# A change to a kernel

A Trainium2 kernel in raw Bass. Each change is traced through the code before it is run; then its result is given, and at the end why.

## The inputs

From the reference program:

~~~python
kernel_name = 'mk_prb_d2_jaxref_r4_9a1ab1'
~~~

The reference program's inputs, by name, type and shape:

~~~text
L0_attn_x: float32 [4, 1024, 256]
L0_attn_Wq: float32 [256, 256]
L0_attn_Wk: float32 [256, 256]
L0_attn_Wv: float32 [256, 256]
L0_ffn_Wr: float32 [256, 8]
L0_ffn_br: float32 [8]
L0_ffn_W1: float32 [8, 256, 1024]
L0_ffn_b1: float32 [8, 1024]
L0_ffn_W2: float32 [8, 1024, 256]
L0_ffn_b2: float32 [8, 256]
L1_attn_W_qkv: float32 [256, 768]
L1_attn_W_out: float32 [256, 256]
L1_ffn_W_r: float32 [256, 256]
L1_ffn_W_k: float32 [256, 256]
L1_ffn_W_v: float32 [256, 256]
L1_ffn_mu_r: float32 [256]
L1_ffn_mu_k: float32 [256]
~~~

## The kernel

This version passes the check below. Parts that the changes do not touch are left out, as marked.

~~~python
from contextlib import ExitStack
import concourse.bass as bass
from concourse import mybir
F32 = mybir.dt.float32
F32R = mybir.dt.float32r
BF16 = mybir.dt.bfloat16
I32 = mybir.dt.int32
U32 = mybir.dt.uint32
ALU = mybir.AluOpType
ACT = mybir.ActivationFunctionType
X = mybir.AxisListType.X
ds = bass.ds
P = 128
EPS = 1e-5
MASKED = -1e30
def hold(eng, semaphore, value, passed):
    eng.wait_ge(semaphore, value)
    eng.sem_inc(passed, 1)
class Shapes:
    def __init__(self, x, W1):
        self.B, self.T, self.D = x.shape
        self.E, _, self.H = W1.shape
        self.N = self.B * self.T
        self.DC = self.D // P
        self.HC = self.H // P
        self.BT = self.T // P
        self.NT = self.N // P
# ... lines 28 to 33 left out
    def sb(name, shape, dt=F32):
        return ctx.enter_context(nc.sbuf_tensor(name, shape, dt))
    s.x_acc = sb("x_acc", [P, s.NT * s.D])
    s.ident = sb("ident", [P, P])
# ... lines 38 to 41 left out
    s.eps = sb("eps", [P, 1])
    s.ps = ctx.enter_context(nc.psum_tensor("ps", [P, 8, 512], F32))
def norm_route_attend(nc, s, x, Wq, Wk, Wv, Wr, br, b1, xn_rows, dispatched):
    B, BT, NT, D, DC, E, K, T, M, MT = s.B, s.BT, s.NT, s.D, s.DC, s.E, s.K, s.T, s.M, s.MT
    ps = s.ps
    with ExitStack() as ctx:
        def sb(name, shape, dt=F32):
            return ctx.enter_context(nc.sbuf_tensor(name, shape, dt))
        def sem(name):
            return ctx.enter_context(nc.semaphore(name))
        xnT = sb("xnT", [P, DC, s.N])
        xn = sb("xn", [P, 2, BT, D])
        xh, xl = sb("xh", [P, DC, T], F32R), sb("xl", [P, DC, T], F32R)
# ... lines 55 to 61 stand in the diff
        ident_b, above = sb("ident_b", [P, P], BF16), sb("above", [P, P], BF16)
        w3 = sb("w3", [P, 3, DC, D])
# ... lines 64 to 72 stand in the diff
        col = sb("col", [P, 8, NT])
        expert_row = sb("expert_row", [P, 6, E])
        expert_int = sb("expert_int", [P, E], I32)
        rank8, tile_no = sb("rank8", [P, E]), sb("tile_no", [P, MT + 1])
        cmp = sb("cmp", [P, MT + 1, E - 1])
        cnt = sb("cnt", [P, MT + 1])
        xrow, slot_now = sb("xrow", [P, 4, D]), sb("slot_now", [P, 4, K], U32)
        x_loaded = [sem(f"x_loaded{b}") for b in range(B)]
        w_loaded, small_loaded = sem("w_loaded"), sem("small_loaded")
        const_ready, zero_ready, zero_filled = sem("const_ready"), sem("zero_ready"), sem("zero_filled")
        wh_ready, wl_ready = sem("wh_ready"), sem("wl_ready")
        b1_turned, b1_ready = sem("b1_turned"), sem("b1_ready")
        stats_done, mv_done, std_done, rstd_done, xn_ready = (sem(n) for n in (
            "stats_done", "mv_done", "std_done", "rstd_done", "xn_ready"))
        xn_stored = [sem(f"xn_stored{u}") for u in range(2)]
        turned, xnT_ready, lgT_mm, lgT_ready, lg_turned, lg_ready = (sem(n) for n in (
            "turned", "xnT_ready", "lgT_mm", "lgT_ready", "lg_turned", "lg_ready"))
        step, passed = sem("step"), sem("passed")
        centered, exp_done, picked, counted, routed = (sem(n) for n in (
# ... lines 92 to 94 left out
        scattered = [sem(f"scattered{u}") for u in range(4)]
        xh_ready, xl_ready, proj_mm, proj_hi, proj_lo = (sem(n) for n in (
            "xh_ready", "xl_ready", "proj_mm", "proj_hi", "proj_lo"))
        score_mm, max_done, prob_ready, prob_turned, pT_hi, pT_lo, pv_mm, inv_done, attended = (sem(n) for n in (
# ... lines 99 to 104 stand in the diff
        def _(sp):
            xv = x.rearrange("b (i p) d -> b p i d", p=P)
            for b in range(B):
                sp.dma_start(s.x_acc[:, b * BT * D:(b + 1) * BT * D].rearrange("p (i d) -> p i d", d=D),
                             xv[b]).then_inc(x_loaded[b], 16)
                if b == 0:
                    sp.dma_start(wr[:, :, :], Wr.rearrange("(c p) e -> p c e", p=P)).then_inc(small_loaded, 16)
                    sp.dma_start(brc[:, :], br.rearrange("(e a) -> e a", a=1)).then_inc(small_loaded, 16)
                    sp.dma_start(b1r[:, :], b1.rearrange("e (c p) -> (e c) p", p=P)).then_inc(small_loaded, 16)
                    for n, w in enumerate((Wq, Wk, Wv)):
                        sp.dma_start(w3[:, n], w.rearrange("(c p) e -> p c e", p=P)).then_inc(w_loaded, 16)
            sp.wait_ge(zero_ready, 1)
# ... lines 117 to 130 stand in the diff
                load_rows(u, u)
            with sp.Fori(1, NT // 4) as g:
                for u in range(4):
                    sp.wait_ge(scattered[u], 16 * K * g)
                    load_rows(4 * g + u, u)
        @block.gpsimd
        def _(pool):
            pool.memset(zero[:, :], 0.0).then_inc(zero_ready, 1)
            pool.memset(s.ident[:, :], 0.0).then_inc(const_ready, 1)
            pool.memset(ident_b[:, :], 0.0).then_inc(const_ready, 1)
            pool.memset(above[:, :], 0.0).then_inc(const_ready, 1)
            pool.memset(earlier[:, :], 1.0).then_inc(const_ready, 1)
            pool.memset(ones[:, :], 1.0).then_inc(const_ready, 1)
            pool.memset(s.eps[:, :], EPS).then_inc(const_ready, 1)
# ... lines 145 to 156 left out
            pool.wait_ge(routed, 1)
            pool.wait_ge(zero_filled, 16)
            def scatter(t, u, turn):
                if turn is not None:
                    hold(pool, scattered[u], 16 * K * turn, passed)
                pool.tensor_copy(slot_now[:, u, :], s.slots[:, ds(K * t, K)]).then_inc(slot_staged, 1)
# ... lines 163 to 172 left out
            for u in range(4):
                pool.wait_ge(scattered[u], 16 * K * (NT // 4))
        @block.tensor
        def _(pe):
# ... lines 177 to 215 stand in the diff
                    if n < 2 * DC * 2:
                        w, m, half = n // 4, n // 2 % 2, n % 2
                        for c in range(DC):
                            mm = three(bank, wh[:, w, c, m * P:(m + 1) * P], wl[:, w, c, m * P:(m + 1) * P],
                                       xh[:, c, half * 512:(half + 1) * 512], xl[:, c, half * 512:(half + 1) * 512],
                                       c == 0, c == DC - 1)
                    else:
                        for j in range(2):
                            i = 2 * (n - 8) + j
                            for c in range(DC):
                                mm = three(bank[:, j * D:(j + 1) * D], xh[:, c, i * P:(i + 1) * P],
# ... lines 227 to 239 stand in the diff
                                       c == 0, False)
# ... lines 241 to 295 stand in the diff
                                       ACT.Copy, scale=D ** -0.5 if n < 4 else 1.0).then_inc(proj_hi, 1)
                    else:
# ... lines 298 to 350 stand in the diff
                op.then_inc(step, 1)
                dve.wait_ge(step, steps[0])
            def per_tile(a):
# ... lines 354 to 359 stand in the diff
            V.tensor_tensor(R[0], lg, per_tile(col[:, 0, :]), ALU.subtract).then_inc(centered, 1)
            dve.wait_ge(exp_done, 1)
            then(V.tensor_reduce(col[:, 1, :], R[1], X, ALU.add))
            then(V.reciprocal(col[:, 2, :], col[:, 1, :]))
            then(V.tensor_tensor(R[2], R[1], per_tile(col[:, 2, :]), ALU.mult))
            def pick(p, best, one_hot, scratch, key):
                then(V.tensor_reduce(best, p, X, ALU.max))
                then(V.tensor_tensor(scratch, p, per_tile(best), ALU.is_equal))
# ... lines 368 to 383 stand in the diff
                op = V.tensor_tensor_scan(R[5][:, :, e], col[:, 0, :], total[:, :, e], 0.0, ALU.mult, ALU.add)
            then(op)
            then(V.tensor_tensor(R[7], R[5], total, ALU.subtract))
            then(V.tensor_scalar(expert_int[:, :], R[5][:, NT - 1, :], float(M - 1), None, ALU.add))
# ... lines 388 to 398 left out
            for k in range(K):
                then(V.tensor_tensor(R[0], R[7], R[3 + k], ALU.mult))
                then(V.tensor_reduce(col[:, 1, :], R[0], X, ALU.add))
                then(V.tensor_copy(sv[:, :, k], col[:, 1, :]))
            then(V.tensor_tensor(cmp[:, :, :], tile_no[:, :].unsqueeze(2).to_broadcast([P, MT + 1, E - 1]),
# ... lines 404 to 449 stand in the diff
    NQ = HC // 2
    ps = s.ps
    with ExitStack() as ctx:
        def sb(name, shape, dt=F32):
            return ctx.enter_context(nc.sbuf_tensor(name, shape, dt))
# ... lines 455 to 464 left out
        b2all = sb("b2all", [P, E * D])
        b2_loaded, passed = sem("b2_loaded"), sem("passed")
# ... lines 467 to 470 left out
        w1_hi, w1_lo, w2_hi, w2_lo = sem("w1_hi"), sem("w1_lo"), sem("w2_hi"), sem("w2_lo")
# ... lines 472 to 485 left out
        def first(g):
            return isinstance(g, int) and g == 0
        def expert_of(eng, g, u):
            return eng.value_load(s.tile_expert[0:1, ds(2 * g + u, 1)], min_val=0, max_val=E - 1)
# ... lines 490 to 496 stand in the diff
                j = 2 * g + u
                e = expert_of(sp, g, u)
                if not first(g):
                    sp.wait_ge(rows_turned, j - 1)
                sp.dma_start(rows[:, u], dispatched[ds(j * M, M), :].rearrange("(s p) d -> p s d", p=P)
                             ).then_inc(rows_loaded[u], 16)
                if not first(g):
                    sp.wait_ge(w1_lo, NQ * (j - 1))
                sp.dma_start(w1raw[:, u], w1v[e]).then_inc(w1_loaded[u], 16)
# ... lines 506 to 511 stand in the diff
            def split(g, u, q):
                pool.tensor_copy(w2h[:, u, 2 * q:2 * q + 2, :], w2raw[:, u, 2 * q:2 * q + 2, :]).then_inc(w2_hi, 1)
            def store(g, u):
                j = 2 * g + u
                hold(pool, y_done, j + 1, passed)
                pool.dma_start(expert_out[ds(j * M, M), :].rearrange("(s p) d -> p s d", p=P), y[:, u]
# ... lines 518 to 521 left out
            def body(g, u):
                if not is_last(g, u):
                    ng, nu = following(g, u)
                    hold(pool, w2_loaded[nu], 16 * ng + 16, passed)
                    if not (isinstance(g, int) and 2 * g + u == 0):
                        hold(pool, down_mm, 2 * g + u, passed)
                    for q in range(NQ):
                        split(ng, nu, q)
                store(g, u)
# ... lines 531 to 534 left out
        def _(pe):
            def three(out, ah, al, bh, bl, start, stop):
                pe.matmul(out, ah, bh, start=start, stop=False, skip_group_check=True)
                pe.matmul(out, ah, bl, start=False, stop=False, skip_group_check=True)
                return pe.matmul(out, al, bh, start=False, stop=stop, skip_group_check=True)
            def turn_rows(g, u):
                pe.wait_ge(rows_loaded[u], 16 * g + 16)
                for c in range(DC):
                    for part in range(MS):
                        mm = pe.transpose(ps[:, 6, c * M + part * P:c * M + (part + 1) * P],
                                          rows[:, u, part, c * P:(c + 1) * P], s.ident[:, :])
                mm.then_inc(rows_turned, 1)
            turn_rows(0, 0)
# ... lines 548 to 555 stand in the diff
                            mm = three(ps[:, q, (k % 2) * M:(k % 2 + 1) * M], w1h[:, u, c, ws], w1l[:, u, c, ws],
                                       xTh[:, c, :], xTl[:, c, :], c == 0, c == DC - 1)
# ... lines 558 to 569 stand in the diff
                        mm = three(ps[:, bank, 0:D], hh[:, k, rs], hl[:, k, rs], w2h[:, u, k, :], w2l[:, u, k, :],
                                   k == 0, k == HC - 1)
                mm.then_inc(down_mm, 1)
            tiles(pe, body)
# ... lines 574 to 581 stand in the diff
                act.activation(xTh[:, :, :], ps[:, 6, :].rearrange("p (c m) -> p c m", c=DC), ACT.Copy
                               ).then_inc(xT_hi, 1)
            turned_hi(0, 0)
            act.wait_ge(w1_loaded[0], 16)
            for q in range(NQ):
                split(0, 0, q)
            def body(g, u):
                j = 2 * g + u
                e = expert_of(act, g, u)
                ng, nu = following(g, u)
                for q in range(NQ):
                    act.wait_ge(up_mm, NQ * j + q + 1)
                    for k in (2 * q, 2 * q + 1):
                        op = act.activation(h32[:, k, :], ps[:, q, (k % 2) * M:(k % 2 + 1) * M], ACT.Relu,
                                            bias=s.b1T[:, ds(e * HC + k, 1)])
                    op.then_inc(relu_done, 1)
                    act.wait_ge(relu_done, NQ * j + q + 1)
                    act.activation(hh[:, 2 * q:2 * q + 2, :], h32[:, 2 * q:2 * q + 2, :], ACT.Copy).then_inc(h_hi, 1)
                    if not is_last(g, u):
                        if q == 0:
                            act.wait_ge(w1_loaded[nu], 16 * ng + 16)
                        split(ng, nu, q)
                if not is_last(g, u):
                    turned_hi(ng, nu)
            tiles(act, body)
        @block.vector
        def _(dve):
# ... lines 609 to 616 stand in the diff
                at = (slice(None), u, slice(2 * q, 2 * q + 2), slice(None))
                V.tensor_tensor(w2l[at], w2raw[at], w2h[at].bitcast(F32), ALU.subtract).then_inc(w2_lo, 1)
            def turned_lo(g, u):
                dve.wait_ge(xT_hi, 2 * g + u + 1)
                V.tensor_tensor(xTl[:, :, :], ps[:, 6, :].rearrange("p (c m) -> p c m", c=DC),
                                xTh[:, :, :].bitcast(F32), ALU.subtract).then_inc(xT_lo, 1)
# ... lines 623 to 627 left out
            dve.wait_ge(b2_loaded, 16)
            def body(g, u):
                j = 2 * g + u
                e = expert_of(dve, g, u)
                ng, nu = following(g, u)
                for q in range(NQ):
                    dve.wait_ge(h_hi, NQ * j + q + 1)
                    at = (slice(None), slice(2 * q, 2 * q + 2), slice(None))
                    V.tensor_tensor(hl[at], h32[at], hh[at].bitcast(F32), ALU.subtract).then_inc(h_lo, 1)
                    if not is_last(g, u):
                        split1(ng, nu, q)
                        split2(ng, nu, q)
                if not is_last(g, u):
                    turned_lo(ng, nu)
                dve.wait_ge(down_mm, j + 1)
                if not first(g):
                    dve.wait_ge(y_stored[u], 16 * g)
                for part in range(MS):
                    op = V.tensor_tensor(y[:, u, part, :], ps[:, 4 + part, 0:D], b2all[:, ds(e * D, D)], ALU.add)
                op.then_inc(y_done, 1)
            tiles(dve, body)
def combine_and_layer1(nc, s, expert_out, W_qkv, W_out, W_r, W_k, W_v, mu_r, mu_k, rope_cos, rope_sin, out):
    B, BT, D, DC, T, K = s.B, s.BT, s.D, s.DC, s.T, s.K
# ... lines 651 to 654 left out
    HB = T // 2
    ps = s.ps
    with ExitStack() as ctx:
        def sb(name, shape, dt=F32):
            return ctx.enter_context(nc.sbuf_tensor(name, shape, dt))
# ... lines 660 to 662 left out
        stats, mv = sb("stats1", [P, BT, 6]), sb("mv1", [P, BT, 2])
        std, rstd, shift = sb("std1", [P, BT]), sb("rstd1", [P, BT]), sb("shift1", [P, BT])
        xn = sb("xn1", [P, BT, D])
        xnT = sb("xnT1", [P, DC, T + 1])
# ... lines 667 to 676 left out
        wraw, wT = sb("wraw", [P, 3, DC, D]), sb("wT", [P, 3, DC, D])
# ... lines 678 to 680 left out
        loaded, const_ready, weights_turned, weights_ready, passed = (sem(n) for n in (
# ... lines 682 to 684 left out
        stats_done, mv_done, std_done, rstd_done, shift_done, xn_ready = (sem(n) for n in (
            "stats_done1", "mv_done1", "std_done1", "rstd_done1", "shift_done1", "xn_ready1"))
        turned, xnT_ready, step_ready, mixed = sem("turned1"), sem("xnT_ready1"), sem("step_ready"), sem("mixed")
        qkv_mm, qkv_out, rotated, straight_done, summed, clipped, exp_done, feat_done = (sem(n) for n in (
# ... lines 689 to 694 left out
        def x_tile(t, n=1):
            return s.x_acc[:, ds(t * D, n * D)]
        def pair_of_tiles(bank):
            return bank.rearrange("p (j d) -> p j d", j=2)
        def sequences(eng, body):
            with eng.Fori(0, B - 1) as b:
                body(b, False)
            body(B - 1, True)
        block = ctx.enter_context(nc.Block())
        @block.sync
        def _(sp):
            def feature_rows(w):
                return w.rearrange("(c p) e -> p c e", p=P)
            sp.dma_start(wqkv[:, :, :], feature_rows(W_qkv)).then_inc(loaded, 16)
            sp.dma_start(wout[:, :, :], feature_rows(W_out)).then_inc(loaded, 16)
            for n, w in enumerate((W_r, W_k, W_v)):
                sp.dma_start(wraw[:, n], feature_rows(w)).then_inc(loaded, 16)
# ... lines 712 to 715 left out
            sp.dma_start(cos[:, :, :], rope_cos.rearrange("(i p) f -> p i f", p=P)).then_inc(loaded, 16)
            sp.dma_start(sin[:, :, :], rope_sin.rearrange("(i p) f -> p i f", p=P)).then_inc(loaded, 16)
            with sp.Fori(0, B) as b:
                sp.wait_ge(final, NG * b + NG)
                sp.dma_start(out.rearrange("b (i p) d -> b p i d", p=P)[b],
                             x_tile(b * BT, BT).rearrange("p (i d) -> p i d", d=D)).then_inc(stored, 16)
            sp.wait_ge(stored, 16 * B)
        @block.gpsimd
        def _(pool):
            pool.memset(same_head[:, :], 1.0).then_inc(const_ready, 1)
            pool.memset(xnT[:, :, 0:1], 0.0).then_inc(const_ready, 1)
# ... lines 727 to 734 left out
            def gather(b):
                for i in range(BT):
# ... lines 737 to 739 left out
                    pool.tensor_copy(slot_now[:, u, :], s.slots[:, ds(K * t, K)]).then_inc(slot_staged, 1)
# ... lines 741 to 746 left out
            def body(b, last):
                hold(pool, xnT_ready, 4 * b + 4, passed)
                pool.tensor_tensor(step_T[:, :, :], xnT[:, :, 1:T + 1], xnT[:, :, 0:T], ALU.subtract
                                   ).then_inc(step_ready, 1)
                for n in range(NG):
                    hold(pool, qkv_out, NG * b + n + 1, passed)
                    src = qk[:, n % 2].rearrange("p j (h f) -> p j h f", f=HD)
                    dst = rot[:, n % 2].rearrange("p j (h f) -> p j h f", f=HD)
                    for half in range(2):
                        to = slice(half * HD // 2, (half + 1) * HD // 2)
                        fro = slice((1 - half) * HD // 2, (2 - half) * HD // 2)
                        table = sin[:, 2 * n:2 * n + 2, to].unsqueeze(2).to_broadcast([P, 2, 2 * D // HD, HD // 2])
                        op = pool.tensor_tensor(dst[:, :, :, to], src[:, :, :, fro], table, ALU.mult)
                    op.then_inc(rotated, 1)
                if not last:
                    gather(b + 1)
                for n in range(NG):
                    hold(pool, out_added, NG * b + n + 1 + NG, passed)
                    pool.tensor_tensor(x_tile(b * BT + 2 * n, 2), x_tile(b * BT + 2 * n, 2),
                                       gate[:, 2 * n:2 * n + 2, :].rearrange("p j d -> p (j d)"), ALU.add
                                       ).then_inc(final, 1)
# ... lines 768 to 779 left out
            def turn(b):
                hold(pe, xn_ready, b + 1, passed)
                for q in range(4):
                    c, half = q // 2, q % 2
                    for i in range(4):
                        mm = pe.transpose(ps[:, q, i * P:(i + 1) * P], xn[:, half * 4 + i, c * P:(c + 1) * P],
                                          s.ident[:, :])
                    mm.then_inc(turned, 1)
# ... lines 788 to 1031 left out
def kernel(**inputs):
# ... lines 1033 to 1036 left out
    _, T, D = inputs["L0_attn_x"].shape
# ... lines 1038 to 1047 left out
~~~

## The check

Each version is built for the chip and then run in the instruction-level simulator with its race detector on. The run must end, and the outputs must be finite and agree with the reference within bounds. A version can fail by a data race, a semaphore race, a deadlock, NaN or inf, wrong values, a read of memory that it has not written, or a refusal by the build. The simulator fills memory that was never written with NaN and refuses most reads of bytes that still belong to an earlier tile.

## Change 1, to the kernel above

~~~diff
--- before.py
+++ after.py
@@ -55,7 +55,6 @@
         qkh, qkl = sb("qkh", [P, 2, DC, T], F32R), sb("qkl", [P, 2, DC, T], F32R)
         vh, vl = sb("vh", [P, BT, D], F32R), sb("vl", [P, BT, D], F32R)
         wh, wl = sb("wh", [P, 3, DC, D], F32R), sb("wl", [P, 3, DC, D], F32R)
-        wraw = xh[:, :, :].rearrange("p c t -> p (c t)")[:, 0:3 * DC * D].bitcast(F32)
         prob = sb("prob", [P, 2, T])
         pTh, pTl = sb("pTh", [P, 2, BT, P], F32R), sb("pTl", [P, 2, BT, P], F32R)
         row_sum, row_inv, neg_max = sb("row_sum", [P, BT]), sb("row_inv", [P, BT]), sb("neg_max", [P, BT])
@@ -64,9 +63,9 @@
         earlier, ones = sb("earlier", [P, P]), sb("ones", [P, P])
         zero = sb("zero", [P, D])
         wr, brc = sb("wr", [P, DC, E]), sb("brc", [E, 1])
-        lgT = sb("lgT", [E, T])
-        stats, mv = sb("stats", [P, BT, 6]), sb("mv", [P, BT, 2])
-        std, rstd = sb("std", [P, BT]), sb("rstd", [P, BT])
+        lgT = sb("lgT", [E, 2, T])
+        stats, mv = sb("stats", [P, NT, 6]), sb("mv", [P, NT, 2])
+        std, rstd = sb("std", [P, NT]), sb("rstd", [P, NT])
         b1r = sb("b1r", [E * s.HC, P])
         logits = sb("logits", [P, NT * E])
         R = [prob[:, n // 4, (n % 4) * NT * E:(n % 4 + 1) * NT * E].rearrange("p (t e) -> p t e", e=E) for n in range(8)]
@@ -99,6 +98,11 @@
             "score_mm", "max_done", "prob_ready", "prob_turned", "pT_hi", "pT_lo", "pv_mm", "inv_done", "attended"))
         def x_tile(t):
             return s.x_acc[:, ds(t * D, D)]
+        def sequences(eng, body):
+            with eng.Fori(0, B - 1) as b:
+                body(b, False)
+            body(B - 1, True)
+        ORDER = (7, 6, 5, 4, 3, 2, 1, 0)
         NPROJ = 2 * DC * (T // 512) + BT // 2
         block = ctx.enter_context(nc.Block())
         @block.sync
@@ -117,14 +121,12 @@
             nz = MT * M // P
             sp.dma_start(dispatched.rearrange("(p n) d -> p n d", p=P),
                          zero[:, :].unsqueeze(1).to_broadcast([P, nz, D])).then_inc(zero_filled, 16)
-            for u in range(2):
-                sp.sem_inc(xn_stored[u], 16)
             for b in range(B):
                 sp.wait_ge(xn_ready, b + 1)
                 sp.dma_start(xn_rows.rearrange("(b i p) d -> b p i d", b=B, p=P)[b], xn[:, b % 2]
                              ).then_inc(xn_stored[b % 2], 16)
             for u in range(2):
-                sp.wait_ge(xn_stored[u], 16 + 16 * (B // 2))
+                sp.wait_ge(xn_stored[u], 16 * (B // 2))
             def load_rows(t, u):
                 sp.dma_start(xrow[:, u], xn_rows[ds(t * P, P), :]).then_inc(row_loaded[u], 16)
             for u in range(4):
@@ -177,39 +179,47 @@
             pe.wait_ge(const_ready, 12)
             pe.wait_ge(small_loaded, 48)
             pe.transpose(ps[:, 7, 0:E * s.HC], b1r[:, :], s.ident[0:E * s.HC, 0:E * s.HC]).then_inc(b1_turned, 1)
-            with pe.Fori(0, B // 2) as g:
-                for u in range(2):
-                    b = 2 * g + u
-                    pe.wait_ge(xn_ready, b + 1)
-                    for q in range(4):
-                        c, half = q // 2, q % 2
-                        for i in range(4):
-                            mm = pe.transpose(ps[:, q, i * P:(i + 1) * P],
-                                              xn[:, u, half * 4 + i, c * P:(c + 1) * P], s.ident[:, :])
-                        mm.then_inc(turned, 1)
-                    pe.wait_ge(xnT_ready, 4 * b + 4)
-                    for half in range(2):
-                        for c in range(DC):
-                            mm = pe.matmul(ps[0:E, 4 + half, :], wr[:, c, :], xnT[:, c, ds(b * T + half * 512, 512)],
-                                           start=(c == 0), stop=(c == DC - 1))
-                    mm.then_inc(lgT_mm, 1)
-                    hold(pe, lgT_ready, b + 1, passed)
-                    for i in range(BT):
-                        mm = pe.transpose(ps[:, 6, i * E:(i + 1) * E], lgT[:, i * P:(i + 1) * P], s.ident[0:E, 0:E])
-                    mm.then_inc(lg_turned, 1)
-            pe.wait_ge(picked, 1)
-            pe.wait_ge(b1_ready, 1)
-            pe.matmul(ps[:, 7, 0:NT * E], earlier[:, :], R[6], start=True, stop=True)
-            pe.matmul(ps[:, 6, 0:NT * E], ones[:, :], R[6], start=True, stop=True).then_inc(counted, 1)
+            def turn_tokens(b):
+                pe.wait_ge(xn_ready, b + 1)
+                for q in range(4):
+                    c, half = q // 2, q % 2
+                    if b > 0:
+                        pe.wait_ge(xnT_ready, 4 * b - 3 + q)
+                    for i in range(4):
+                        mm = pe.transpose(ps[:, q, i * P:(i + 1) * P],
+                                          xn[:, b % 2, half * 4 + i, c * P:(c + 1) * P], s.ident[:, :])
+                    mm.then_inc(turned, 1)
+            def route(b):
+                pe.wait_ge(xnT_ready, 4 * b + 4)
+                if b > 0:
+                    pe.wait_ge(lgT_ready, b)
+                for half in range(2):
+                    for c in range(DC):
+                        at = b * T + half * 512
+                        mm = pe.matmul(ps[0:E, 4 + half, :], wr[:, c, :], xnT[:, c, at:at + 512],
+                                       start=(c == 0), stop=(c == DC - 1))
+                mm.then_inc(lgT_mm, 1)
+            def turn_logits(b):
+                pe.wait_ge(lgT_ready, b + 1)
+                if b > 0:
+                    pe.wait_ge(lg_ready, b)
+                for i in range(BT):
+                    mm = pe.transpose(ps[:, 6, i * E:(i + 1) * E], lgT[:, b % 2, i * P:(i + 1) * P],
+                                      s.ident[0:E, 0:E])
+                mm.then_inc(lg_turned, 1)
+            for n in range(B + 2):
+                if n < B:
+                    turn_tokens(n)
+                if 0 < n <= B:
+                    route(n - 1)
+                if n > 1:
+                    turn_logits(n - 2)
             def three(out, ah, al, bh, bl, start, stop):
                 pe.matmul(out, ah, bh, start=start, stop=False, skip_group_check=True)
                 pe.matmul(out, ah, bl, start=False, stop=False, skip_group_check=True)
                 return pe.matmul(out, al, bh, start=False, stop=stop, skip_group_check=True)
-            pe.wait_ge(wl_ready, 1)
-            pe.wait_ge(routed, 1)
-            with pe.Fori(0, B) as b:
-                pe.wait_ge(xl_ready, b + 1)
-                for n in range(NPROJ):
+            def project(b, results):
+                for n in results:
                     if n >= 4:
                         pe.wait_ge(proj_lo, NPROJ * b + n - 3)
                     bank = ps[:, n % 4, :]
@@ -227,13 +237,22 @@
                                            xl[:, c, i * P:(i + 1) * P], wh[:, 2, c, :], wl[:, 2, c, :],
                                            c == 0, c == DC - 1)
                     mm.then_inc(proj_mm, 1)
-                def scores(i):
-                    if i == 0:
-                        pe.wait_ge(proj_lo, NPROJ * b + NPROJ)
+            pe.wait_ge(wl_ready, 1)
+            pe.wait_ge(xl_ready, 1)
+            project(0, range(NPROJ))
+            pe.wait_ge(picked, 1)
+            pe.matmul(ps[:, 7, 0:NT * E], earlier[:, :], R[6], start=True, stop=True)
+            pe.matmul(ps[:, 6, 0:NT * E], ones[:, :], R[6], start=True, stop=True).then_inc(counted, 1)
+            pe.wait_ge(routed, 1)
+            def attend(b, last):
+                def scores(a):
+                    i = ORDER[a]
+                    if a < 2:
+                        pe.wait_ge(proj_lo, NPROJ * b + 10 + 2 * a)
                     L = (i + 1) * P
                     for h in range((L + 511) // 512):
                         w = min(512, L - 512 * h)
-                        bank = ps[:, 2 * (i % 2) + h, 0:w]
+                        bank = ps[:, 2 * (a % 2) + h, 0:w]
                         for c in range(DC):
                             qs, ks = slice(i * P, i * P + P), slice(512 * h, 512 * h + w)
                             mm = three(bank, qkh[:, 0, c, qs], qkl[:, 0, c, qs], qkh[:, 1, c, ks], qkl[:, 1, c, ks],
@@ -241,55 +260,72 @@
                     mm = pe.matmul(bank[:, w - P:w], ident_b[:, :], above[:, :], start=False, stop=True,
                                    skip_group_check=True)
                     mm.then_inc(score_mm, 1)
-                def turn(i):
-                    pe.wait_ge(prob_ready, BT * b + i + 1)
-                    if i > 0:
-                        pe.wait_ge(pT_lo, BT * b + i)
+                def turn(a):
+                    pe.wait_ge(prob_ready, BT * b + a + 1)
+                    if a > 0:
+                        pe.wait_ge(pT_lo, BT * b + a)
+                    for j in range(ORDER[a] + 1):
+                        mm = pe.transpose(ps[:, 4 + j // 4, (j % 4) * P:(j % 4 + 1) * P],
+                                          prob[:, a % 2, j * P:(j + 1) * P], s.ident[:, :])
+                    mm.then_inc(prob_turned, 1)
+                def values(a):
+                    i = ORDER[a]
+                    pe.wait_ge(pT_lo, BT * b + a + 1)
+                    pe.wait_ge(attended, BT * b + a + 1)
                     for j in range(i + 1):
-                        mm = pe.transpose(ps[:, 4 + j // 4, (j % 4) * P:(j % 4 + 1) * P],
-                                          prob[:, i % 2, j * P:(j + 1) * P], s.ident[:, :])
-                    mm.then_inc(prob_turned, 1)
-                def values(i):
-                    pe.wait_ge(pT_lo, BT * b + i + 1)
-                    pe.wait_ge(attended, BT * b + i + 1)
-                    for j in range(i + 1):
-                        mm = three(ps[:, 6 + i % 2, 0:D], pTh[:, i % 2, j], pTl[:, i % 2, j], vh[:, j, :], vl[:, j, :],
+                        mm = three(ps[:, 6 + a % 2, 0:D], pTh[:, a % 2, j], pTl[:, a % 2, j], vh[:, j, :], vl[:, j, :],
                                    j == 0, j == i)
                     mm.then_inc(pv_mm, 1)
                 scores(0)
-                for i in range(BT):
-                    if i + 1 < BT:
-                        scores(i + 1)
-                    turn(i)
-                    if i > 0:
-                        values(i - 1)
+                for a in range(BT):
+                    if a + 1 < BT:
+                        scores(a + 1)
+                    turn(a)
+                    if 0 < a < BT - 1:
+                        values(a - 1)
+                if not last:
+                    pe.wait_ge(xl_ready, b + 2)
+                    project(b + 1, range(8))
+                values(BT - 2)
                 values(BT - 1)
+                if not last:
+                    project(b + 1, range(8, NPROJ))
+            sequences(pe, attend)
         @block.scalar
         def _(act):
             act.wait_ge(b1_turned, 1)
             act.activation(s.b1T[:, :], ps[:, 7, 0:E * s.HC], ACT.Copy).then_inc(b1_ready, 1)
-            act.wait_ge(w_loaded, 48)
-            act.activation(wh[:, :, :, :], w3[:, :, :, :], ACT.Copy).then_inc(wh_ready, 1)
             act.wait_ge(const_ready, 12)
             act.wait_ge(small_loaded, 48)
-            with act.Fori(0, B) as b:
+            def deviation(b):
                 act.wait_ge(mv_done, b + 1)
-                act.activation(std[:, :], mv[:, :, 1], ACT.Sqrt, bias=s.eps[:, 0:1]).then_inc(std_done, 1)
-                for q in range(4):
-                    act.wait_ge(turned, 4 * b + q + 1)
-                    act.activation(xnT[:, q // 2, ds(b * T + q % 2 * 512, 512)], ps[:, q, :], ACT.Copy
-                                   ).then_inc(xnT_ready, 1)
-                act.wait_ge(lgT_mm, b + 1)
-                act.activation(lgT[:, :], ps[0:E, 4:6, :], ACT.Identity, bias=brc[:, 0:1]).then_inc(lgT_ready, 1)
-                act.wait_ge(lg_turned, b + 1)
-                act.activation(logits[:, ds(b * BT * E, BT * E)], ps[:, 6, 0:BT * E], ACT.Copy).then_inc(lg_ready, 1)
-            act.wait_ge(centered, 1)
-            act.activation(R[1], R[0], ACT.Exp).then_inc(exp_done, 1)
-            act.wait_ge(routed, 1)
-            with act.Fori(0, B) as b:
-                act.activation(xh[:, :, :], xnT[:, :, ds(b * T, T)], ACT.Copy).then_inc(xh_ready, 1)
-                act.wait_ge(xl_ready, b + 1)
-                for n in range(NPROJ):
+                at = slice(b * BT, (b + 1) * BT)
+                act.activation(std[:, at], mv[:, at, 1], ACT.Sqrt, bias=s.eps[:, 0:1]).then_inc(std_done, 1)
+            deviation(0)
+            for n in range(B + 2):
+                if n + 1 < B:
+                    deviation(n + 1)
+                if n < B:
+                    for q in range(4):
+                        act.wait_ge(turned, 4 * n + q + 1)
+                        at = n * T + q % 2 * 512
+                        act.activation(xnT[:, q // 2, at:at + 512], ps[:, q, :], ACT.Copy).then_inc(xnT_ready, 1)
+                if 0 < n <= B:
+                    act.wait_ge(lgT_mm, n)
+                    if n > 2:
+                        act.wait_ge(lg_turned, n - 2)
+                    act.activation(lgT[:, (n - 1) % 2, :], ps[0:E, 4:6, :].rearrange("e h t -> e (h t)"), ACT.Identity,
+                                   bias=brc[:, 0:1]).then_inc(lgT_ready, 1)
+                if n > 1:
+                    act.wait_ge(lg_turned, n - 1)
+                    at = (n - 2) * BT * E
+                    act.activation(logits[:, at:at + BT * E], ps[:, 6, 0:BT * E], ACT.Copy).then_inc(lg_ready, 1)
+                if n == B:
+                    act.wait_ge(w_loaded, 48)
+                    act.activation(wh[:, :, :, :], w3[:, :, :, :], ACT.Copy).then_inc(wh_ready, 1)
+                    act.activation(xh[:, :, :], xnT[:, :, 0:T], ACT.Copy).then_inc(xh_ready, 1)
+            def project_hi(b, results):
+                for n in results:
                     act.wait_ge(proj_mm, NPROJ * b + n + 1)
                     if n < 8:
                         act.activation(qkh[:, n // 4, n // 2 % 2, n % 2 * 512:(n % 2 + 1) * 512], ps[:, n % 4, :],
@@ -298,53 +334,66 @@
                         act.activation(vh[:, 2 * (n - 8):2 * (n - 8) + 2, :],
                                        ps[:, n % 4, :].rearrange("p (j d) -> p j d", j=2), ACT.Copy
                                        ).then_inc(proj_hi, 1)
-                def softmax(i):
-                    act.wait_ge(max_done, BT * b + i + 1)
+            act.wait_ge(centered, 1)
+            act.activation(R[1], R[0], ACT.Exp).then_inc(exp_done, 1)
+            project_hi(0, range(NPROJ))
+            act.wait_ge(routed, 1)
+            def attend(b, last):
+                def softmax(a):
+                    i = ORDER[a]
+                    act.wait_ge(max_done, BT * b + a + 1)
                     L = (i + 1) * P
-                    act.activation(prob[:, i % 2, 0:L], ps[:, 2 * (i % 2):2 * (i % 2) + 2, :].rearrange(
+                    act.activation(prob[:, a % 2, 0:L], ps[:, 2 * (a % 2):2 * (a % 2) + 2, :].rearrange(
                         "p h k -> p (h k)")[:, 0:L], ACT.Exp, bias=neg_max[:, i:i + 1],
                         accum_out=row_sum[:, i:i + 1]).then_inc(prob_ready, 1)
-                def turned_hi(i):
-                    act.wait_ge(prob_turned, BT * b + i + 1)
-                    act.wait_ge(attended, BT * b + i + 1)
-                    L = (i + 1) * P
-                    act.activation(pTh[:, i % 2, 0:i + 1, :].rearrange("p j q -> p (j q)"),
+                def turned_hi(a):
+                    act.wait_ge(prob_turned, BT * b + a + 1)
+                    act.wait_ge(attended, BT * b + a + 1)
+                    L = (ORDER[a] + 1) * P
+                    act.activation(pTh[:, a % 2, 0:ORDER[a] + 1, :].rearrange("p j q -> p (j q)"),
                                    ps[:, 4:6, :].rearrange("p h k -> p (h k)")[:, 0:L], ACT.Copy).then_inc(pT_hi, 1)
                 softmax(0)
-                for i in range(BT):
-                    if i + 1 < BT:
-                        softmax(i + 1)
-                    turned_hi(i)
+                for a in range(BT):
+                    if a + 1 < BT:
+                        softmax(a + 1)
+                    if a == 4 and not last:
+                        act.activation(xh[:, :, :], xnT[:, :, ds((b + 1) * T, T)], ACT.Copy).then_inc(xh_ready, 1)
+                    turned_hi(a)
+                if not last:
+                    project_hi(b + 1, range(NPROJ))
+            sequences(act, attend)
         @block.vector
         def _(dve):
             V = nc.vector
             dve.sem_inc(attended, 2)
             dve.wait_ge(const_ready, 12)
-            for h in range(2):
-                dve.wait_ge(x_loaded[h], 16)
-            dve.wait_ge(wh_ready, 1)
-            V.tensor_tensor(wl[:, :, :, :], w3[:, :, :, :], wh[:, :, :, :].bitcast(F32), ALU.subtract
-                            ).then_inc(wl_ready, 1)
-            for h in range(2, B):
-                dve.wait_ge(x_loaded[h], 16)
-            with dve.Fori(0, B // 2) as g:
-                for u in range(2):
-                    b = 2 * g + u
-                    for i in range(BT):
-                        op = V.bn_stats(stats[:, i, :], x_tile(b * BT + i))
-                    op.then_inc(stats_done, 1)
-                    hold(dve, stats_done, b + 1, passed)
-                    for i in range(BT):
-                        op = V.bn_aggr(mv[:, i, :], stats[:, i, :])
-                    op.then_inc(mv_done, 1)
-                    dve.wait_ge(std_done, b + 1)
-                    V.reciprocal(rstd[:, :], std[:, :]).then_inc(rstd_done, 1)
-                    dve.wait_ge(rstd_done, b + 1)
-                    dve.wait_ge(xn_stored[u], 16 * g + 16)
-                    for i in range(BT):
-                        op = V.tensor_scalar(xn[:, u, i, :], x_tile(b * BT + i), mv[:, i, 0:1], rstd[:, i:i + 1],
-                                             ALU.subtract, ALU.mult)
-                    op.then_inc(xn_ready, 1)
+            def statistics(b):
+                dve.wait_ge(x_loaded[b], 16)
+                for t in range(b * BT, (b + 1) * BT):
+                    op = V.bn_stats(stats[:, t, :], x_tile(t))
+                op.then_inc(stats_done, 1)
+                dve.wait_ge(stats_done, b + 1)
+                for t in range(b * BT, (b + 1) * BT):
+                    op = V.bn_aggr(mv[:, t, :], stats[:, t, :])
+                op.then_inc(mv_done, 1)
+            def normalize(b):
+                dve.wait_ge(std_done, b + 1)
+                at = slice(b * BT, (b + 1) * BT)
+                V.reciprocal(rstd[:, at], std[:, at]).then_inc(rstd_done, 1)
+                dve.wait_ge(rstd_done, b + 1)
+                if b >= 2:
+                    dve.wait_ge(turned, 4 * (b - 1))
+                    dve.wait_ge(xn_stored[b % 2], 16)
+                for i in range(BT):
+                    t = b * BT + i
+                    op = V.tensor_scalar(xn[:, b % 2, i, :], x_tile(t), mv[:, t, 0:1], rstd[:, t:t + 1],
+                                         ALU.subtract, ALU.mult)
+                op.then_inc(xn_ready, 1)
+            statistics(0)
+            for b in range(B):
+                normalize(b)
+                if b + 1 < B:
+                    statistics(b + 1)
             steps = [0]
             def then(op):
                 steps[0] += 1
@@ -354,6 +403,22 @@
                 return a.unsqueeze(2).to_broadcast([P, NT, E])
             def per_expert(a):
                 return a.unsqueeze(1).to_broadcast([P, NT, E])
+            def project_lo(b, results):
+                for n in results:
+                    dve.wait_ge(proj_hi, NPROJ * b + n + 1)
+                    if n < 8:
+                        at = (slice(None), n // 4, n // 2 % 2, slice(n % 2 * 512, (n % 2 + 1) * 512))
+                        V.scalar_tensor_tensor(qkl[at], ps[:, n % 4, :], D ** -0.5 if n < 4 else 1.0,
+                                               qkh[at].bitcast(F32), ALU.mult, ALU.subtract).then_inc(proj_lo, 1)
+                    else:
+                        at = (slice(None), slice(2 * (n - 8), 2 * (n - 8) + 2), slice(None))
+                        V.tensor_tensor(vl[at], ps[:, n % 4, :].rearrange("p (j d) -> p j d", j=2),
+                                        vh[at].bitcast(F32), ALU.subtract).then_inc(proj_lo, 1)
+            dve.wait_ge(wh_ready, 1)
+            V.tensor_tensor(wl[:, :, :, :], w3[:, :, :, :], wh[:, :, :, :].bitcast(F32), ALU.subtract
+                            ).then_inc(wl_ready, 1)
+            dve.wait_ge(xh_ready, 1)
+            V.tensor_tensor(xl[:, :, :], xnT[:, :, 0:T], xh[:, :, :].bitcast(F32), ALU.subtract).then_inc(xl_ready, 1)
             lg = logits[:, :].rearrange("p (t e) -> p t e", e=E)
             dve.wait_ge(lg_ready, B)
             then(V.tensor_reduce(col[:, 0, :], lg, X, ALU.max))
@@ -368,16 +433,20 @@
                 then(V.tensor_tensor(scratch, scratch, per_expert(rank8[:, :]), ALU.mult))
                 then(V.tensor_reduce(key, scratch, X, ALU.max))
                 then(V.tensor_tensor(one_hot, scratch, per_tile(key), ALU.is_equal))
+            project_lo(0, range(0, 2))
             pick(R[2], col[:, 3, :], R[3], R[0], col[:, 4, :])
+            project_lo(0, range(2, 5))
             then(V.scalar_tensor_tensor(R[1], R[3], -4.0, R[2], ALU.mult, ALU.add))
             pick(R[1], col[:, 5, :], R[4], R[0], col[:, 4, :])
             V.tensor_tensor(R[6], R[3], R[4], ALU.add).then_inc(picked, 1)
+            project_lo(0, range(5, 8))
             then(V.tensor_tensor(col[:, 6, :], col[:, 3, :], col[:, 5, :], ALU.add))
             then(V.reciprocal(col[:, 7, :], col[:, 6, :]))
             gv = s.gates[:, :].rearrange("p (t k) -> p t k", k=K)
             then(V.tensor_tensor(gv[:, :, 0], col[:, 3, :], col[:, 7, :], ALU.mult))
             then(V.tensor_tensor(gv[:, :, 1], col[:, 5, :], col[:, 7, :], ALU.mult))
             then(V.memset(col[:, 0, :], 1.0))
+            project_lo(0, range(8, NPROJ))
             dve.wait_ge(counted, 1)
             total = ps[:, 6, 0:NT * E].rearrange("p (t e) -> p t e", e=E)
             for e in range(E):
@@ -404,46 +473,45 @@
                                  expert_row[:, 2, 0:E - 1].unsqueeze(1).to_broadcast([P, MT + 1, E - 1]), ALU.is_ge))
             then(V.tensor_reduce(cnt[:, :], cmp[:, :, :], X, ALU.add))
             V.tensor_copy(s.tile_expert[:, :], cnt[:, :]).then_inc(routed, 1)
-            with dve.Fori(0, B) as b:
-                dve.wait_ge(xh_ready, b + 1)
-                V.tensor_tensor(xl[:, :, :], xnT[:, :, ds(b * T, T)], xh[:, :, :].bitcast(F32), ALU.subtract
-                                ).then_inc(xl_ready, 1)
-                for n in range(NPROJ):
-                    dve.wait_ge(proj_hi, NPROJ * b + n + 1)
-                    if n < 8:
-                        at = (slice(None), n // 4, n // 2 % 2, slice(n % 2 * 512, (n % 2 + 1) * 512))
-                        V.scalar_tensor_tensor(qkl[at], ps[:, n % 4, :], D ** -0.5 if n < 4 else 1.0,
-                                               qkh[at].bitcast(F32), ALU.mult, ALU.subtract).then_inc(proj_lo, 1)
-                    else:
-                        at = (slice(None), slice(2 * (n - 8), 2 * (n - 8) + 2), slice(None))
-                        V.tensor_tensor(vl[at], ps[:, n % 4, :].rearrange("p (j d) -> p j d", j=2),
-                                        vh[at].bitcast(F32), ALU.subtract).then_inc(proj_lo, 1)
-                def row_max(i):
-                    dve.wait_ge(score_mm, BT * b + i + 1)
+            def attend(b, last):
+                def row_max(a):
+                    i = ORDER[a]
+                    dve.wait_ge(score_mm, BT * b + a + 1)
                     L = (i + 1) * P
-                    V.tensor_reduce(neg_max[:, i:i + 1], ps[:, 2 * (i % 2):2 * (i % 2) + 2, :].rearrange(
+                    V.tensor_reduce(neg_max[:, i:i + 1], ps[:, 2 * (a % 2):2 * (a % 2) + 2, :].rearrange(
                         "p h k -> p (h k)")[:, 0:L], X, ALU.max, negate=True).then_inc(max_done, 1)
-                def turned_lo(i):
-                    dve.wait_ge(pT_hi, BT * b + i + 1)
-                    L = (i + 1) * P
-                    V.tensor_tensor(pTl[:, i % 2, 0:i + 1, :].rearrange("p j q -> p (j q)"),
-                                    ps[:, 4:6, :].rearrange("p h k -> p (h k)")[:, 0:L],
-                                    pTh[:, i % 2, 0:i + 1, :].rearrange("p j q -> p (j q)").bitcast(F32),
+                def turned_lo(a):
+                    dve.wait_ge(pT_hi, BT * b + a + 1)
+                    n = ORDER[a] + 1
+                    V.tensor_tensor(pTl[:, a % 2, 0:n, :].rearrange("p j q -> p (j q)"),
+                                    ps[:, 4:6, :].rearrange("p h k -> p (h k)")[:, 0:n * P],
+                                    pTh[:, a % 2, 0:n, :].rearrange("p j q -> p (j q)").bitcast(F32),
                                     ALU.subtract).then_inc(pT_lo, 1)
-                def add_attention(i):
+                def add_attention(a):
+                    i = ORDER[a]
                     V.reciprocal(row_inv[:, i:i + 1], row_sum[:, i:i + 1]).then_inc(inv_done, 1)
-                    dve.wait_ge(inv_done, BT * b + i + 1)
-                    dve.wait_ge(pv_mm, BT * b + i + 1)
-                    V.scalar_tensor_tensor(x_tile(b * BT + i), ps[:, 6 + i % 2, 0:D], row_inv[:, i:i + 1],
+                    dve.wait_ge(inv_done, BT * b + a + 1)
+                    dve.wait_ge(pv_mm, BT * b + a + 1)
+                    V.scalar_tensor_tensor(x_tile(b * BT + i), ps[:, 6 + a % 2, 0:D], row_inv[:, i:i + 1],
                                            x_tile(b * BT + i), ALU.mult, ALU.add).then_inc(attended, 1)
                 row_max(0)
-                for i in range(BT):
-                    if i + 1 < BT:
-                        row_max(i + 1)
-                    turned_lo(i)
-                    if i > 0:
-                        add_attention(i - 1)
+                for a in range(BT):
+                    if a + 1 < BT:
+                        row_max(a + 1)
+                    if a == 5 and not last:
+                        dve.wait_ge(xh_ready, b + 2)
+                        V.tensor_tensor(xl[:, :, :], xnT[:, :, ds((b + 1) * T, T)], xh[:, :, :].bitcast(F32),
+                                        ALU.subtract).then_inc(xl_ready, 1)
+                    turned_lo(a)
+                    if 0 < a < BT - 1:
+                        add_attention(a - 1)
+                if not last:
+                    project_lo(b + 1, range(8))
+                add_attention(BT - 2)
                 add_attention(BT - 1)
+                if not last:
+                    project_lo(b + 1, range(8, NPROJ))
+            sequences(dve, attend)
 def experts(nc, s, W1, W2, b2, dispatched, expert_out):
     D, DC, E, H, HC, M, MT = s.D, s.DC, s.E, s.H, s.HC, s.M, s.MT
     MS = M // P
@@ -490,7 +558,6 @@
         block = ctx.enter_context(nc.Block())
         @block.sync
         def _(sp):
-            sp.dma_start(b2all[:, :], b2.rearrange("e d -> (e d)").partition_broadcast(P)).then_inc(b2_loaded, 16)
             w1v = W1.rearrange("e (c p) h -> e p c h", p=P)
             w2v = W2.rearrange("e (k p) d -> e p k d", p=P)
             def load(g, u):
@@ -506,6 +573,9 @@
                 if not first(g):
                     sp.wait_ge(w2_lo, NQ * (j - 1))
                 sp.dma_start(w2raw[:, u], w2v[e]).then_inc(w2_loaded[u], 16)
+                if isinstance(g, int) and j == 0:
+                    sp.dma_start(b2all[:, :], b2.rearrange("e d -> (e d)").partition_broadcast(P)
+                                 ).then_inc(b2_loaded, 16)
             tiles(sp, load)
         @block.gpsimd
         def _(pool):
@@ -548,8 +618,8 @@
             def body(g, u):
                 j = 2 * g + u
                 pe.wait_ge(xT_lo, j + 1)
-                pe.wait_ge(w1_lo, NQ * (j + 1))
                 for q in range(NQ):
+                    pe.wait_ge(w1_lo, NQ * j + q + 1)
                     for k in (2 * q, 2 * q + 1):
                         for c in range(DC):
                             ws = slice(k * P, (k + 1) * P)
@@ -558,12 +628,12 @@
                     mm.then_inc(up_mm, 1)
                 if not is_last(g, u):
                     turn_rows(*following(g, u))
-                pe.wait_ge(w2_lo, NQ * (j + 1))
                 if not (isinstance(g, int) and j == 0):
                     pe.wait_ge(y_done, j)
                 for k in range(HC):
                     if k % 2 == 0:
                         pe.wait_ge(h_lo, NQ * j + k // 2 + 1)
+                        pe.wait_ge(w2_lo, NQ * j + k // 2 + 1)
                     for part in range(MS):
                         bank = 5 if part else 4
                         rs = slice(part * P, (part + 1) * P)
@@ -574,8 +644,7 @@
         @block.scalar
         def _(act):
             def split(g, u, q):
-                c, half = q // 2, q % 2
-                at = (slice(None), u, c, slice(half * H // 2, (half + 1) * H // 2))
+                at = (slice(None), u, slice(None), slice(q * H // NQ, (q + 1) * H // NQ))
                 act.activation(w1h[at], w1raw[at], ACT.Copy).then_inc(w1_hi, 1)
             def turned_hi(g, u):
                 act.wait_ge(rows_turned, 2 * g + u + 1)
@@ -609,8 +678,7 @@
             V = nc.vector
             def split1(g, u, q):
                 dve.wait_ge(w1_hi, NQ * (2 * g + u) + q + 1)
-                c, half = q // 2, q % 2
-                at = (slice(None), u, c, slice(half * H // 2, (half + 1) * H // 2))
+                at = (slice(None), u, slice(None), slice(q * H // NQ, (q + 1) * H // NQ))
                 V.tensor_tensor(w1l[at], w1raw[at], w1h[at].bitcast(F32), ALU.subtract).then_inc(w1_lo, 1)
             def split2(g, u, q):
                 dve.wait_ge(w2_hi, NQ * (2 * g + u) + q + 1)
~~~

### Trace

1. Hunks in order.
 - `wraw` view removed. `lgT` becomes [E,2,T]; `stats`, `mv`, `std`, `rstd` get NT tiles.
 - `sequences` and `ORDER` added.
 - SP: seeding of `xn_stored` removed, final wait lowered.
 - PE: token turning, routing matmuls and logit turning are unrolled over n=0..B+1. `project` is split out; `project(0)` runs before the counting matmuls. Attention goes in `ORDER`, and `project(b+1)` sits around the last two `values`.
 - ACT and DVE: matching reorder over banks 0-7.
 - Experts: `b2all` load later, w1 split by hidden columns, waits on `w1_lo` and `w2_lo` per q.

2. Sizes. `2 * (n - 8) + j` with `n < 2 * DC * 2` equal to 8 gives DC=2, D=256. T=1024 gives BT=8, NPROJ=12. R needs 4·NT·E ≤ 1024, which fits NT=32, E=8, B=4. HC=8, NQ=4, and `ps[:, 6, :]` split by DC gives M=256; MT near 40.

3. Space in bytes, per partition. Shared: 32768+512+256+256+256+164+4 = 34216, with lines 38-41 inferred. Block: xnT 32768, xn 16384, xh/xl 16384, qkh/qkl 32768, vh/vl 16384, wh/wl 12288, prob 8192, pTh/pTl 16384, rows 96, bf16 pair 512, w3 6144, earlier/ones 1024, zero 1024, wr/brc 68. That reaches 194636. lgT 8192, statistics 1280, b1r 512, logits 1024, col 1024, expert 224, rank8/tile_no 196, cmp 1148, cnt 164, xrow 4096, slot_now 32 give 212528. The Trainium skill's SBUF page leaves about 208 KiB, about 212,800. It fits by some 300 bytes, less what rounding small tensors to 32 bytes adds. Tight, and partly inferred.

4. `xn` reuse without the seed. `normalize(2)` waits `turned` ≥ 4, batch 0 turned, and `xn_stored[0]` ≥ 16. The second store to slot 0 needs `xn_ready` ≥ 3, so only the first can meet that 16. Final wait: two DMAs per slot, 32 = 16*(4//2). Both counts agree.

5. Start pipeline, can it stall? DVE: statistics(0), then normalize(0) needs `std_done` 1, from `deviation(0)`. ACT n=0 runs `deviation(1)`, needing `mv_done` 2, which DVE gives right after normalize(0). At n=2, `deviation(3)` needs statistics(3), behind normalize(2), behind `turned` 4: already given. normalize(3) needs `turned` 8; turn_tokens(1) needs `xnT_ready` 1..4 from ACT n=0. No cycle.

6. Banks there. turn_tokens(1), q=0 waits `xnT_ready` 1, q=3 waits 4: each bank's copy is done. route(b) waits `lgT_ready` b before banks 4/5. turn_logits(b) waits `lg_ready` b before bank 6. `lgT` slot 0 is rewritten at ACT n=3 after `lg_turned` ≥ 1; slot 1 at n=4 after ≥ 2. At n=5 ACT needs `lg_turned` 4, PE needs `lgT_ready` 4 and `lg_ready` 3, both given at n=4.

7. Does ACT read its own `xnT` too early for the first `xh`? At n=4 ACT has waited `lgT_mm` 4, which PE raises after `xnT_ready` 16. Ordered. DVE rereads `mv` in normalize after `std_done`, itself behind `mv_done`. Ordered.

8. The removed `b1_ready` wait before bank 7. `picked` follows `lg_ready` 4, raised by later ACT instructions than the b1T copy; the PSUM page states ACT's queue is strict FIFO, so that copy lies behind them. Bank 6's last logits copy is covered by the same value.

9. project(0) against routing. R lives in `prob`; projections touch xh, xl, wh, wl, qk*, v* and banks 0-3, none of them R. DVE does lo 0-1, 2-4, 5-7 around the picks and 8-11 before `counted`. PE result 11 needs `proj_lo` 8, which DVE reaches without `counted`. ACT does exp first, then `project_hi`, then `routed`. Progress holds. DVE's `then` steps keep their own waits, and `prob` is first rewritten after ACT's `routed`.

10. Scores. a=0 uses banks 0,1, last holding results 8,9: the wait is 12b+10. a=1 uses banks 2,3, results 10,11: 12b+12. All of `vl` is thus ready before values(0). scores(a+1) follows turn(a-1), which waits `prob_ready` for softmax(a-1), so the bank is free. Row i=7 has L=1024 and i=0 has L=128; each read covers only written columns, and the mask lands in the last 128.

11. Attended counts, seeded with 2. values(6) needs 8b+7, five adds; values(7) and turned_hi(7) need 8b+8, six adds. DVE's loop performs adds 0..5 by a=6, and add 5 needs values(5), issued by PE at a=6. pTh[1] for a=7 was last read by values(5): closed by add 5. Next batch's turned_hi(0) needs 8b+9, seven adds, so values(6) is past. turn(0) next batch writes banks 4,5 after values(7) waited `pT_lo` 8b+8.

12. project(b+1). Results 0-3 overwrite banks 0-3 with no `proj_lo` wait; turn(7) already waited `prob_ready` 8b+8, so maxima and softmaxes are done. qkh is overwritten after `proj_mm`, raised behind every score matmul, and the tensor page gives in-order matmul completion. vh is overwritten only from results 8-11, behind values(7) on PE. The DVE order lo(0..7), add 6, add 7, lo(8..11) matches PE; ACT's hi list waits for PE only. PE result 8 needs `proj_lo` +5. No cycle.

13. `xh` rewritten at a=4: ACT consumed all 12 `proj_mm` of b, so the matmul readers are done, and xl(b) preceded them. `xl` at a=5 waits `xh_ready` b+2; the counts are 1 initially plus one per attend. PE waits `xl_ready` b+2. They match, with no extra production in the last batch.

14. row_sum and neg_max use i=ORDER[a]; semaphores use a, in call order 0..7. add_attention(a) runs after turned_lo(a), so `pT_hi` places ACT's softmax sum before the reciprocal. x tiles use i throughout.

15. Experts. Split q now covers both c and columns 256q..256q+255; PE's k=2q,2q+1 reads exactly those, behind `w1_lo` 4j+q+1. ACT overwrites the other slot after `up_mm` of tile j, so tile j-1's reads are over. `w2_lo` 4j+k//2+1 matches rows 2q,2q+1. The b2 load is gated to j==0 as an integer; `tiles` is left out, but the `first(g)` forms indicate a peeled integer first tile. DVE waits `b2_loaded` 16, met by that single load.

16. Weighing: no failing order or count was found. Riskiest access is the early projection into banks 0-3 while the last softmaxes drain, closed by `pe.wait_ge(prob_ready, BT * b + a + 1)` in turn(7). What remains is the narrow SBUF total. The forecast is a pass.

Verdict before the run: it passes the check (chance of passing: 87 in 100).

### Result

The version passed the check.

## Why change 1 passed

A near version failed with a data race:

~~~text
PsumBankConflict: PSUM bank conflict (core 0): PE WRITE(ps) and the earlier Activation READ(ps) both use PSUM bank 0, partitions 0-31, and nothing orders them: the earlier instruction is Activation instruction #70 and engine PE is only synchronized with Activation instructions through #69.
Prior Instruction I-1430 : ACT Activation wait:S[proj_mm]>=R[Activation_tmp_1427] out=[dt.float32r@vh_set:[[2048, 128], [1, 512]]] in=[dt.float32@ps_set:[[4096, 128], [1, 512]], 0, 1, 0] func=ActivationFunctionType.Copy  update:S[proj_hi]++1
[cut]
~~~

From that version to this one:

~~~diff
--- before.py
+++ after.py
@@ -248,6 +248,6 @@
                 def scores(a):
                     i = ORDER[a]
-                    if a == 0:
-                        pe.wait_ge(proj_lo, NPROJ * b + 8)
+                    if a < 2:
+                        pe.wait_ge(proj_lo, NPROJ * b + 10 + 2 * a)
                     L = (i + 1) * P
                     for h in range((L + 511) // 512):
@@ -271,6 +271,4 @@
                 def values(a):
                     i = ORDER[a]
-                    if a == 0:
-                        pe.wait_ge(proj_lo, NPROJ * b + NPROJ)
                     pe.wait_ge(pT_lo, BT * b + a + 1)
                     pe.wait_ge(attended, BT * b + a + 1)
~~~

`ps[:, n % 4, :]` leaves projection results 8, 9, 10 and 11 in banks 0 to 3. The first two score rows then overwrite them, through `ps[:, 2 * (a % 2) + h, 0:w]`: row a=0 takes banks 0 and 1, row a=1 banks 2 and 3.

The line that keeps this right is `pe.wait_ge(proj_lo, NPROJ * b + 10 + 2 * a)`. It gives 12b+10 for a=0 and 12b+12 for a=1. Each `proj_lo` increment follows DVE's own read and its wait on `proj_hi`, so both engines have finished with the bank.

The near version waited only for `NPROJ * b + 8` at a=0, which covers results 0 to 7. Its message shows the rest: the ACT copy into the start of `vh` reads bank 0, which is result 8, and PE is synchronized only through Activation #69. The PE instruction is not named; by the code it is likely the first score matmul. Its `NPROJ * b + NPROJ` wait stood in `values(0)`, behind those writes.

The old kernel waited for `NPROJ * b + NPROJ` at `i == 0`. The rule comes from the message and the PSUM page: two engines on one bank and quadrant need an order. On a chip the near version could raise `PSUM_COLLISION` or corrupt data (not run).

The trace in hindsight. The forecast was right. Step 10 decided it: "the wait is 12b+10" for results 8 and 9, and 12b+12 for 10 and 11, the same pairs that the near version left open. Steps 2 and 3 inferred sizes from partly hidden lines, and step 15 took the peeled first tile from the left-out `tiles`. The pass settles that the build found room, that no deadlock arose and that the b2 load was met. Step 16 named the early projection as the riskiest access, although the score rows after the projection were the place that broke nearby; step 10 had already closed it.

To carry over. When a reorder lets one phase's writes follow another phase's results in rotating PSUM banks, list the last result left in each bank and check that the wait count covers that result's last reader, not merely the inputs of the new matmul.
